# A change to a kernel

A Trainium2 kernel in raw Bass. Each change is traced through the code before it is run; then its result is given, and at the end why.

## The inputs

From the reference program:

~~~python
kernel_name = 'mk_decoder_preln_d1_seqx_r4_4040d3'
~~~

The reference program's inputs, by name, type and shape:

~~~text
x: float32 [16, 128, 256]
ctx_1024: float32 [16, 128, 256]
L0_attn_w_q: float32 [256, 256]
L0_attn_w_k: float32 [256, 256]
L0_attn_w_v: float32 [256, 256]
L0_xattn_Wq: float32 [8, 128, 256]
L0_xattn_bq: float32 [8, 128]
L0_xattn_Wk: float32 [8, 128, 256]
L0_xattn_bk: float32 [8, 128]
L0_xattn_Wv: float32 [8, 128, 256]
L0_xattn_bv: float32 [8, 128]
L0_xattn_Wc: float32 [256, 1024]
L0_xattn_bc: float32 [256]
L0_ffn_rw1: float32 [256, 256]
L0_ffn_rb1: float32 [256]
L0_ffn_rw2: float32 [256, 8]
L0_ffn_rb2: float32 [8]
L0_ffn_ew1: float32 [8, 256, 512]
L0_ffn_eb1: float32 [8, 512]
L0_ffn_ew2: float32 [8, 512, 256]
L0_ffn_eb2: float32 [8, 256]
~~~

## The kernel

This version passes the check below. Parts that the changes do not touch are left out, as marked.

~~~python
from contextlib import ExitStack
import numpy as np
import concourse.bass as bass
from concourse import mybir
F32 = mybir.dt.float32
F16 = mybir.dt.float16
BF16 = mybir.dt.bfloat16
U32 = mybir.dt.uint32
ALU = mybir.AluOpType
ACT = mybir.ActivationFunctionType
AX = mybir.AxisListType.X
P = 128
B, L, D = 16, 128, 256
GB = 4
G = B // GB
TOK = GB * L
KC = D // P
# ... lines 18 to 20 left out
E, HID = 8, 512
EPS = 1e-5
NEG = -1e30
# ... lines 24 to 37 left out
def attention_phase(nc, shared, dram, debug_out=None):
# ... lines 39 to 42 left out
    ident, iota8 = cols["ident"], cols["iota8"]
    with ExitStack() as ctx:
        def sb(name, shape, dt=F32):
            return ctx.enter_context(nc.sbuf_tensor(name, shape, dt))
        def bank(name):
            return ctx.enter_context(nc.psum_tensor(name, [P, 512], F32))
        def sem(name):
            return ctx.enter_context(nc.semaphore(name))
# ... lines 51 to 61 left out
        cst = sb("cst", [P, 2 * P + 5 * P])
        cosT = cst[:, 0:P]
        sinT = cst[:, P:2 * P]
        masks = sb("masks", [P, 5, P], BF16)
        identb = sb("identb", [P, P], BF16)
# ... lines 67 to 72 left out
        xTh, xTl, cTh, cTl = (room.take(KC, TOK) for _ in range(4))
        nh, nl, cl = (room.take(GB, D) for _ in range(3))
# ... lines 75 to 82 left out
        mx2, nm2, sum2, inv2 = (sb(n, [P, 2, 4]) for n in ("mx2", "nm2", "sum2", "inv2"))
        oT = sb("oT", [P, 2, H, P])
        x1, x2 = sb("x1", [P, GB, D]), sb("x2", [P, GB, D])
# ... lines 86 to 96 left out
        wvf = v2[:, 2:4, :]
        r1f = x2[:, 0:2, :]
        wqf = qT[:, 0:4, :].rearrange("p a b -> p (a b)").rearrange("p (c n) -> p c n", c=KC)
        tpA, tpB, pj0, pj1, sc0, sc1, ov, op = (
            bank(n) for n in ("tpA", "tpB", "pj0", "pj1", "sc0", "sc1", "ov", "op"))
        pj, sc = (pj0, pj1), (sc0, sc1)
        tpA_full, tpA_free = sem("tpA_full"), sem("tpA_free")
        tpB_full, tpB_free = sem("tpB_full"), sem("tpB_free")
        pj_full, pj_free = (sem("pj0_full"), sem("pj1_full")), (sem("pj0_free"), sem("pj1_free"))
        sc_full, sc_free = (sem("sc0_full"), sem("sc1_full")), (sem("sc0_free"), sem("sc1_free"))
        ov_full, ov_free = sem("ov_full"), sem("ov_free")
        op_full, op_free = sem("op_full"), sem("op_free")
        TPA, TPB, PJ, SC, OV, OP = 8, 7, 14, (8, 6), 10, 6
        LAST = (SC[0] * G - 3, SC[1] * G - 2)
        const_in, w1_in, wk_in, wv_in, wq_in = (sem(n) for n in ("const_in", "w1_in", "wk_in", "wv_in", "wq_in"))
        wc_in, r_in, xg_in, cg_in, table_in, bc_in = (
            sem(n) for n in ("wc_in", "r_in", "xg_in", "cg_in", "table_in", "bc_in"))
        ready, nhalf_set = sem("ready"), sem("nhalf_set")
        w1_hi, w1_lo, w2_hi, w2_lo, r1_hi, r1_lo = (
            sem(n) for n in ("w1_hi", "w1_lo", "w2_hi", "w2_lo", "r1_hi", "r1_lo"))
        ln = {k: {s: sem(f"ln{k}_{s}") for s in ("stats", "aggr", "var", "pow", "rstd", "xn", "hi", "lo")}
              for k in (1, 2, 3)}
        c_hi, c_lo = sem("c_hi"), sem("c_lo")
        rope_add = sem("rope_add")
        max1, neg1, inv1_done, x1_bias = (
            sem(n) for n in ("max1", "neg1", "inv1_done", "x1_bias"))
        max2, neg2, inv2_done, norm2, x2_done = (
            sem(n) for n in ("max2", "neg2", "inv2_done", "norm2", "x2_done"))
        base_done, r_tanh, r_xb, r_hid = (sem(n) for n in ("base_done", "r_tanh", "r_xb", "r_hid"))
        lg_done, top8, top8i, gdiff, gexp, gsum, gate1, gate2, ixf_done, hot, wrow, wrow2 = (
            sem(n) for n in ("lg_done", "top8", "top8i", "gdiff", "gexp", "gsum", "gate1", "gate2",
                             "ixf_done", "hot", "wrow", "wrow2"))
        kept, dbg, waited = sem("kept"), sem("dbg"), sem("waited")
# ... lines 130 to 134 left out
        def _(sp):
# ... lines 136 to 141 left out
            sp.dma_start(cst[:], consts).then_inc(table_in, 16)
            sp.dma_start(bias[:], xbias).then_inc(table_in, 16)
            sp.dma_start(wvf, w2a[:, :, 1024:2048]).then_inc(wv_in, 16)
            sp.dma_start(wqf, w2a[:, :, 2048:3072]).then_inc(wq_in, 16)
# ... lines 146 to 151 left out
            with sp.Fori(1, G) as g:
# ... lines 153 to 165 left out
            if debug_out is not None:
# ... lines 167 to 170 left out
        def _(pool):
            pool.memset(nhalf[:], -0.5).then_inc(nhalf_set, 1)
            pool.wait_ge(nhalf_set, 1)
            def power(k, n):
                pool.wait_ge(ln[k]["var"], n + 1)
                pool.tensor_tensor(rstd[:], veps[:], nhalf[:], ALU.pow).then_inc(ln[k]["pow"], 1)
            def front(g, r=None):
                for i, dst in enumerate((qr, kr)):
                    pool.wait_ge(pj_free[0], PJ * g + i + 1)
                    pool.wait_ge(pj_free[1], PJ * g + i + 1)
                    if r is not None:
                        pool.wait_ge(max1, g)
# ... lines 183 to 197 stand in the diff
                                     (TPA * g + 4, TPB * g + 3)[n % 2] + (n - 2) // 2 + 1)
                    pool.wait_ge(inv2_done, 8 * g + n + 1)
                    pool.tensor_tensor(pn2[:, n % 2], p2[:, n % 2],
                                       inv2[:, n % 2, :].unsqueeze(2).to_broadcast([P, 4, P]), ALU.mult)\
                        .then_inc(norm2, 1)
            power(1, 0)
            pool.wait_ge(bc_in, 16)
            front(0)
            with pool.Fori(0, G - 1) as g:
# ... lines 207 to 209 left out
            power(3, G - 1)
        @block.scalar
        def _(act):
            copy = lambda out, in_, scale=1.0: act.activation(out, in_, ACT.Copy, scale=scale)
            def high(k, n, dst):
                act.wait_ge(ln[k]["xn"], n + 1)
                copy(dst, xn[:]).then_inc(ln[k]["hi"], 1)
            def early(g):
                act.wait_ge(tpA_full, TPA * (g - 1) + 4)
# ... lines 219 to 229 stand in the diff
                    act.wait_ge(pj_full[s], PJ * g + 2 + 4 * kind + j // 2 + 1)
                    if kind == 1:
                        h0 = 512 * (j % 2)
                        copy(v2[:, j // 2, h0:h0 + 512], pj[s][:], DOWN).then_inc(pj_free[s], 1)
                    else:
                        out, b = ((kT, H + j), None, (qT, j))[kind]
                        act.activation(out[:, j, :], pj[s][:], ACT.Identity, bias=bias[:, b:b + 1],
                                       scale=DOWN).then_inc(pj_free[s], 1)
# ... lines 238 to 248 left out
            def weights_high(i, q, src):
                act.wait_ge(q, 16)
                copy(w2h[:, :, 1024 * i:1024 * i + 1024], src, UP).then_inc(w2_hi, 1)
            def front(g, r=None):
                for i, (bank_, full, free, use) in enumerate(((ov, ov_full, ov_free, OV * g), (op, op_full, op_free, OP * g))):
                    act.wait_ge(full, use + 1)
# ... lines 255 to 272 stand in the diff
                    act.wait_ge(sc_full[0], SC[0] * r + 7)
                    copy(rTh[:], sc0[:].bitcast(F16)).then_inc(sc_free[0], 1)
                project(g, 1, range(4))
                if r is not None:
                    act.wait_ge(rope_add, 2 * g + 2)
                    router(r, SC[0] * r + 6, SC[1] * r + 4)
                else:
# ... lines 280 to 287 stand in the diff
                    gate_exp(r)
# ... lines 289 to 296 stand in the diff
                    act.wait_ge(neg2, 8 * g + n + 1)
                    for i in range(4):
                        last = act.activation(p2[:, s, i, :], sc[s][:, i * P:(i + 1) * P], ACT.Exp,
                                              bias=nm2[:, s, i:i + 1], scale=1.0,
# ... lines 301 to 314 stand in the diff
                back(g, True)
                front(g + 1, g)
            back(G - 1, False)
            for i in range(4):
                act.wait_ge(up_in[i], 16)
                copy(up_h[:, 2 * i:2 * i + 2].rearrange("p e c n -> p e (c n)"), up_f[:, 2 * i:2 * i + 2, :],
# ... lines 321 to 323 left out
            copy(rTh[:], sc0[:].bitcast(F16)).then_inc(sc_free[0], 1)
# ... lines 325 to 327 left out
        def _(dve):
            def norm(k, n, src):
                for b in range(GB):
                    last = dve.bn_stats(stats[:, b, :], src[:, b, :])
                last.then_inc(ln[k]["stats"], 1)
                dve.wait_ge(ln[k]["stats"], n + 1)
                dve.sem_inc(waited, 1)
                for b in range(GB):
                    last = dve.bn_aggr(mv[:, b, :], stats[:, b, :])
                last.then_inc(ln[k]["aggr"], 1)
                dve.wait_ge(ln[k]["aggr"], n + 1)
                dve.tensor_scalar(veps[:], mv[:, :, 1], EPS, None, ALU.add).then_inc(ln[k]["var"], 1)
            def normed(k, n, src):
                dve.wait_ge(ln[k]["pow"], n + 1)
                dve.tensor_scalar(rstd_up[:], rstd[:], UP, None, ALU.mult).then_inc(ln[k]["rstd"], 1)
                dve.wait_ge(ln[k]["rstd"], n + 1)
                for b in range(GB):
                    last = dve.tensor_scalar(xn[:, b, :], src[:, b, :], mv[:, b, 0:1], rstd_up[:, b:b + 1],
                                             ALU.subtract, ALU.mult)
                last.then_inc(ln[k]["xn"], 1)
            def low(k, n, hi, dst):
                dve.wait_ge(ln[k]["xn"], n + 1)
                dve.wait_ge(ln[k]["hi"], n + 1)
                dve.tensor_tensor(dst, xn[:], hi, ALU.subtract).then_inc(ln[k]["lo"], 1)
            def context_low(g):
                dve.wait_ge(c_hi, g + 1)
                dve.scalar_tensor_tensor(out=cl[:], in0=cg[:], scalar=UP, in1=ch[:], op0=ALU.mult,
                                         op1=ALU.subtract).then_inc(c_lo, 1)
            def early(g, part):
                if part == 0:
                    dve.wait_ge(xg_in, 16 * (g + 1))
                    norm(1, g, xg)
                elif part == 1:
                    normed(1, g, xg)
                else:
                    dve.wait_ge(tpB_full, TPB * (g - 1) + 3)
                    low(1, g, nh[:], nl[:])
                    context_low(g)
            def turned(g, part):
                dve.wait_ge(tpB_full, TPB * g + 1 + part)
                dve.tensor_copy((xTl, cTl)[part][:], tpB[:].bitcast(F16)).then_inc(tpB_free, 1)
            def weights_low2(i, src):
                dve.wait_ge(w2_hi, i + 1)
                dve.scalar_tensor_tensor(out=w2l[:, :, 1024 * i:1024 * i + 1024], in0=src, scalar=UP,
                                         in1=w2h[:, :, 1024 * i:1024 * i + 1024], op0=ALU.mult,
                                         op1=ALU.subtract).then_inc(w2_lo, 1)
            def weights_low(i):
                dve.wait_ge(up_hi, i + 1)
                dve.scalar_tensor_tensor(out=up_l[:, 2 * i:2 * i + 2].rearrange("p e c n -> p e (c n)"),
                                         in0=up_f[:, 2 * i:2 * i + 2, :], scalar=UP,
                                         in1=up_h[:, 2 * i:2 * i + 2].rearrange("p e c n -> p e (c n)"),
                                         op0=ALU.mult, op1=ALU.subtract).then_inc(up_lo, 1)
            def rows_low(r):
                normed(3, r, x2)
                dve.wait_ge(ln[3]["xn"], r + 1)
                dve.scalar_tensor_tensor(out=base[:, bass.ds(r * GB, GB), :], in0=xn[:], scalar=1.0 / UP, in1=x2[:],
                                         op0=ALU.mult, op1=ALU.add).then_inc(base_done, 1)
                low(3, r, row[:, :, 0:D], row[:, :, D:2 * D])
            def router_turned(r, u1):
                dve.wait_ge(sc_full[1], u1 + 1)
                dve.tensor_copy(rTl[:], sc1[:].bitcast(F16)).then_inc(sc_free[1], 1)
            def router(r, u0, u1):
                for m in range(KC):
                    dve.wait_ge(r_tanh, KC * r + m + 1)
                    dve.tensor_scalar(xb[:, m, :], sc[m][:], DOWN, rb1s[:, m:m + 1], ALU.mult, ALU.add)\
                        .then_inc(sc_free[m], 1)
                    dve.wait_ge(sc_free[m], (u0, u1)[m] + 2)
                    dve.scalar_tensor_tensor(out=xb[:, m, :], in0=th[:, m, :], scalar=1.0, in1=xb[:, m, :],
                                             op0=ALU.add, op1=ALU.mult).then_inc(r_hid, 1)
            def choose(r, u0):
                dve.wait_ge(sc_full[0], u0 + 3)
                dve.scalar_tensor_tensor(out=lg[:], in0=sc0[:, 0:GB * E].rearrange("p (b e) -> p b e", b=GB),
                                         scalar=0.5, in1=rb2s[:].unsqueeze(1).to_broadcast([P, GB, E]),
                                         op0=ALU.mult, op1=ALU.add).then_inc(sc_free[0], 1)
                dve.wait_ge(sc_free[0], u0 + 3)
# ... lines 403 to 412 left out
                iob = iota8.unsqueeze(1).to_broadcast([P, GB, E])
# ... lines 414 to 417 left out
                dve.tensor_tensor(m1[:], iob, ixf[:, :, 0:1].to_broadcast([P, GB, E]), ALU.is_equal)
                dve.tensor_tensor(m2[:], iob, ixf[:, :, 1:2].to_broadcast([P, GB, E]), ALU.is_equal).then_inc(hot, 1)
                dve.wait_ge(gexp, r + 1)
                dve.tensor_scalar(gs[:], ge[:], 1.0, None, ALU.add).then_inc(gsum, 1)
                dve.wait_ge(gsum, r + 1)
                dve.reciprocal(g1[:], gs[:]).then_inc(gate1, 1)
                dve.wait_ge(gate1, r + 1)
                dve.tensor_tensor(g2[:], ge[:], g1[:], ALU.mult).then_inc(gate2, 1)
# ... lines 426 to 428 left out
                dve.tensor_tensor(m1[:], m1[:], g1[:].unsqueeze(2).to_broadcast([P, GB, E]), ALU.mult)
                dve.tensor_tensor(m2[:], m2[:], g2[:].unsqueeze(2).to_broadcast([P, GB, E]), ALU.mult)\
                    .then_inc(wrow, 1)
                dve.wait_ge(wrow, r + 1)
                dve.tensor_tensor(wcols, m1[:], m2[:], ALU.add).then_inc(wrow2, 1)
            def front(g, r=None):
                cosb = cosT.unsqueeze(1).to_broadcast([P, GB, P])
                sinb = sinT.unsqueeze(1).to_broadcast([P, GB, P])
                for i in range(2):
                    if r is not None or i:
                        dve.wait_ge(rope_add, 2 * g + i)
                    for half in range(2):
                        dve.wait_ge(pj_full[half], PJ * g + i + 1)
                        src = pj[half][:].rearrange("p (b t) -> p b t", b=GB)
                        dve.tensor_tensor(rope[:, 3 * half].rearrange("p (b t) -> p b t", b=GB), src, cosb, ALU.mult)
# ... lines 444 to 454 stand in the diff
                dve.wait_ge(max1, g + 1)
                dve.tensor_scalar(nm1[:], mx1[:], -ATTN_SCALE, None, ALU.mult).then_inc(neg1, 1)
                dve.wait_ge(sc_free[0], s1)
                dve.reciprocal(inv1[:], sum1[:]).then_inc(inv1_done, 1)
                if r is not None:
                    router_turned(r, SC[1] * r + 4)
                else:
                    weights_low2(2, wqf)
                dve.wait_ge(inv1_done, g + 1)
                for i, (bank_, full, free, use) in enumerate(((ov, ov_full, ov_free, OV * g), (op, op_full, op_free, OP * g))):
                    dve.wait_ge(full, use + 2)
                    for b in (2 * i, 2 * i + 1):
                        last = dve.scalar_tensor_tensor(out=x1[:, b, :], in0=bank_[:, (b % 2) * D:(b % 2 + 1) * D],
                                                        scalar=inv1[:, b:b + 1], in1=xg[:, b, :],
                                                        op0=ALU.mult, op1=ALU.add)
# ... lines 470 to 472 left out
                norm(2, g, x1)
                normed(2, g, x1)
                if r is not None:
                    router(r, SC[0] * r + 6, SC[1] * r + 4)
                else:
                    dve.wait_ge(r1_hi, 1)
                    dve.scalar_tensor_tensor(out=r1l[:], in0=r1f, scalar=UP, in1=r1h[:], op0=ALU.mult,
                                             op1=ALU.subtract).then_inc(r1_lo, 1)
                low(2, g, nh[:], nl[:])
                dve.wait_ge(tpB_full, TPB * g + 3)
                dve.tensor_copy(xTl[:], tpB[:].bitcast(F16)).then_inc(tpB_free, 1)
# ... lines 484 to 490 stand in the diff
                        dve.tensor_reduce(mx2[:, s, :], sc[s][:].rearrange("p (b t) -> p b t", b=4), AX, ALU.max)\
                            .then_inc(max2, 1)
                        dve.wait_ge(max2, 8 * g + n + 1)
                        dve.tensor_scalar(nm2[:, s, :], mx2[:, s, :], -1.0, None, ALU.mult).then_inc(neg2, 1)
                    if n == 0:
                        for j in (6, 7):
# ... lines 497 to 508 stand in the diff
                        dve.wait_ge(full, ((TPA * g + 4), (TPB * g + 3))[m % 2] + m // 2 + 1)
                        if m >= 2:
                            dve.wait_ge(ov_full, OV * g + 2 + m - 1)
                        dve.tensor_copy(pT2[:, m % 2].rearrange("p a b -> p (a b)"), src[:]).then_inc(free, 1)
                    if 3 <= n < 11:
# ... lines 514 to 518 left out
                        dve.tensor_tensor(oT[:, (m // 2) % 2, hh:hh + 4, :],
                                          ov[:].rearrange("p (b t) -> p b t", b=4),
                                          bias[:, 2 * H + hh:2 * H + hh + 4].unsqueeze(2).to_broadcast([P, 4, P]),
                                          ALU.add).then_inc(ov_free, 1)
                    if n >= 6 and n % 2 == 0:
                        b = (n - 6) // 2
                        if b == 0:
# ... lines 526 to 533 stand in the diff
                        weights_low(0)
                dve.wait_ge(op_free, OP * (g + 1))
            dve.wait_ge(xg_in, 16)
            norm(1, 0, xg)
# ... lines 538 to 554 stand in the diff
                front(g + 1, g)
            back(G - 1, False)
            norm(3, G - 1, x2)
            rows_low(G - 1)
# ... lines 559 to 565 left out
        def _(pe):
            def transposes(bankA, bankB, hi, lo, fullA, fullB):
                for dst, src, full in ((bankA, hi, fullA), (bankB, lo, fullB)):
                    view = dst[:].bitcast(F16)
# ... lines 570 to 579 left out
            def turn_tokens(g, after=True):
                pe.wait_ge(ln[1]["hi"], g + 1)
                pe.wait_ge(ln[1]["lo"], g + 1)
                if after:
                    pe.wait_ge(tpA_free, TPA * g)
                    pe.wait_ge(tpB_free, TPB * g)
                transposes(tpA, tpB, lambda b, c: nh[:, b, c * P:(c + 1) * P],
                           lambda b, c: nl[:, b, c * P:(c + 1) * P], tpA_full, tpB_full)
            def turn_context(g):
                pe.wait_ge(tpA_free, TPA * g + 1)
# ... lines 590 to 592 left out
                transposes(tpA, tpB, lambda b, c: ch[:, b, c * P:(c + 1) * P],
                           lambda b, c: cl[:, b, c * P:(c + 1) * P], tpA_full, tpB_full)
            def project(g, kind, js):
                for j in js:
                    pe.wait_ge(pj_free[j % 2], PJ * g + 2 + 4 * kind + j // 2)
                    if kind == 1:
                        b, n0 = j // 2, 1024 + 512 * (j % 2)
                        last = three(pj[j % 2][:],
                                     lambda c: cTh[:, c, b * P:(b + 1) * P], lambda c: cTl[:, c, b * P:(b + 1) * P],
                                     lambda c: w2h[:, c, n0:n0 + 512], lambda c: w2l[:, c, n0:n0 + 512])
                    else:
                        n0 = 1024 * kind + P * j
                        src = (cTh, cTl) if kind == 0 else (xTh, xTl)
                        last = three(pj[j % 2][:],
                                     lambda c: w2h[:, c, n0:n0 + P], lambda c: w2l[:, c, n0:n0 + P],
                                     lambda c: src[0][:, c, :], lambda c: src[1][:, c, :])
                    last.then_inc(pj_full[j % 2], 1)
            def turn_rows(r, u0, u1):
                pe.wait_ge(ln[3]["hi"], r + 1)
                pe.wait_ge(ln[3]["lo"], r + 1)
                pe.wait_ge(sc_free[0], u0)
                pe.wait_ge(sc_free[1], u1)
                transposes(sc0, sc1, lambda b, c: row[:, b, c * P:(c + 1) * P],
                           lambda b, c: row[:, b, D + c * P:D + (c + 1) * P], sc_full[0], sc_full[1])
            def router_hidden(r, u0, u1):
                pe.wait_ge(sc_free[0], u0 + 1)
                pe.wait_ge(sc_free[1], u1 + 1)
# ... lines 620 to 622 left out
            def logits(r, u0):
                pe.wait_ge(r_hid, KC * (r + 1))
                pe.wait_ge(sc_free[0], u0 + 2)
# ... lines 626 to 630 left out
            def front(g, r=None):
                pe.wait_ge(tpA_free, TPA * g + 1)
                pe.wait_ge(tpB_free, TPB * g + 1)
                for i in range(4):
# ... lines 635 to 638 left out
                    three(pj[i % 2][:], lambda c: w1h[:, c, i * P:(i + 1) * P], lambda c: w1l[:, c, i * P:(i + 1) * P],
                          lambda c: xTh[:, c, :], lambda c: xTl[:, c, :]).then_inc(pj_full[i % 2], 1)
# ... lines 641 to 652 left out
                pe.wait_ge(tpA_free, TPA * g + 2)
# ... lines 654 to 656 left out
                if r is None:
                    pe.wait_ge(ready, 2)
                else:
                    pe.wait_ge(sc_free[0], SC[0] * r + 5)
# ... lines 661 to 671 left out
                else:
                    pe.wait_ge(sc_free[0], 1)
                for b in range(GB):
                    last = pe.transpose(tpA[:, b * P:(b + 1) * P], p1[:, b, :], ident)
                last.then_inc(tpA_full, 1)
# ... lines 677 to 680 left out
                pe.wait_ge(tpA_free, TPA * g + 3)
# ... lines 682 to 697 left out
            def back(g, more):
                pe.wait_ge(tpA_free, TPA * g + 4)
                pe.wait_ge(tpB_free, TPB * g + 3)
                project(g, 2, range(6))
                for n in range(8 + 4):
                    if n < 8:
                        s, b, h0 = n % 2, n // 2, 4 * (n % 2)
                        t = slice(b * P, (b + 1) * P)
                        if n != 1:
                            pe.wait_ge(sc_free[s], (SC[0] * g + 1, SC[1] * g)[s] + n // 2)
# ... lines 708 to 718 left out
                    if 2 <= n < 10:
# ... lines 720 to 722 left out
                        pe.wait_ge(norm2, 8 * g + m + 1)
# ... lines 724 to 727 left out
                    if 3 <= n < 11:
                        m = n - 3
                        b, h0 = m // 2, 4 * (m % 2)
                        free, use = ((tpA_free, TPA * g + 4), (tpB_free, TPB * g + 3))[m % 2]
# ... lines 732 to 738 left out
                    if n == 10 and more:
# ... lines 740 to 748 left out
                if more:
                    turn_context(g + 1)
            pe.wait_ge(ready, 1)
# ... lines 752 to 761 left out
            with pe.Fori(0, G - 1) as g:
                back(g, True)
                front(g + 1, g)
            back(G - 1, False)
            turn_rows(G - 1, *LAST)
# ... lines 767 to 773 stand in the diff
CONSTS = (("before", P), ("iota_p", P), ("iota_t", TILES), ("steps", B), ("less", E * E), ("token", B), ("iota8", E),
          ("ident", P))
def expert_phase(nc, shared, dram, out):
# ... lines 777 to 779 left out
    before, iota_p, iota_t, steps, less, token, iota8 = (cols[k] for k, _ in CONSTS[:7])
    with ExitStack() as ctx:
        def sb(name, shape, dt=F32):
            return ctx.enter_context(nc.sbuf_tensor(name, shape, dt))
        def bank(name):
            return ctx.enter_context(nc.psum_tensor(name, [P, 512], F32))
        def sem(name):
            return ctx.enter_context(nc.semaphore(name))
        down = sb("down", [P, E, MC, D])
        b1 = sb("b1", [P, E * MC])
        b2f, b2h, b2l = sb("b2f", [2, E * D]), sb("b2h", [2, E * D], F16), sb("b2l", [2, E * D], F16)
        ones2 = sb("ones2", [2, P], F16)
        hot = sb("hot", [P, 2, B, E])
        both = sb("both", [P, B, E], F16)
        beforeh, onesh = sb("beforeh", [P, P], F16), sb("onesh", [P, P], F16)
        iotah = sb("iotah", [P, P], F16)
        over = sb("over", [P, E, B])
        ntiles, mixed, first, last_t, first_s = (sb("ntiles", [P, E]), sb("mixed", [P, E, E]), sb("first", [P, E]),
                                                 sb("last_t", [P, E]), sb("first_s", [P, E]))
        count = sb("count", [P, E])
# ... lines 800 to 808 stand in the diff
        below, texp = sb("below", [P, TILES, E]), sb("texp", [P, TILES])
        texp_i = sb("texp_i", [P, TILES], mybir.dt.int32)
        got = [sb(f"got{s}", [P, RW], U32) for s in range(SLOTS)]
        xt = [sb(f"xt{s}", [P, 4, P], F16) for s in range(SLOTS)]
# ... lines 813 to 816 left out
        rank = bank("rank")
        table = bank("table")
        tp = rank
# ... lines 820 to 826 stand in the diff
        gathered = [sem(f"gathered{s}") for s in range(SLOTS)]
        scattered = [sem(f"scattered{s}") for s in range(SLOTS)]
        tp_full, tp_free = sem("tp_full"), sem("tp_free")
        h_full, silu_done = sem("h_full"), sem("silu_done")
        y_full, y_free = sem("y_full"), sem("y_free")
        z_in, out_done = [sem(f"z_in{g}") for g in range(G)], sem("out_done")
        summed, fin_done = sem("summed"), sem("fin_done")
# ... lines 834 to 837 left out
        def _(sp):
# ... lines 839 to 841 left out
            sp.wait_ge(b2_lo, 1)
            sp.dma_start(b2h[1:2, :], b2l[1:2, :]).then_inc(b2_lo_in, 16)
            for s in range(SLOTS):
                sp.wait_ge(scattered[s], 16 * (TILES // SLOTS))
# ... lines 846 to 852 left out
        def _(pool):
            def gather(t):
                s = t % SLOTS
                if t >= SLOTS:
                    pool.wait_ge(tp_free, t - SLOTS + 1)
                pool.indirect_dma_start(got[s][:], None, rows,
                                        bass.IndirectOffsetOnAxis(src_row[:, t:t + 1], 0),
# ... lines 860 to 868 stand in the diff
            pool.wait_ge(idx_done, 1)
            for t in range(TILES):
                gather(t)
                if t >= SLOTS:
                    scatter(t - SLOTS)
            for t in range(TILES - SLOTS, TILES):
                scatter(t)
        @block.scalar
        def _(act):
            act.wait_ge(small_in, 32)
            act.activation(b2f[:], b2f[:], ACT.Copy, scale=UP).then_inc(b2_up, 1)
            act.wait_ge(b2_up, 1)
            act.activation(b2h[:], b2f[:], ACT.Copy).then_inc(b2_hi, 1)
            act.preload_act_table(ACT.Silu)
            act.wait_ge(texp_done, 1)
            with act.Fori(0, TILES // SLOTS) as i:
# ... lines 885 to 891 left out
            for s in range(SLOTS):
                act.wait_ge(scattered[s], 16 * (TILES // SLOTS))
# ... lines 894 to 899 left out
        def _(dve):
            step = [0]
            def done(ins):
                step[0] += 1
                ins.then_inc(chain, 1)
                dve.wait_ge(chain, step[0])
# ... lines 906 to 908 left out
            for k in range(2):
                ins = dve.tensor_tensor(hot[:, k], iota8.unsqueeze(1).to_broadcast([P, B, E]),
                                        eidx[:, :, k:k + 1].to_broadcast([P, B, E]), ALU.is_equal)
            done(ins)
            done(dve.tensor_tensor(both[:], hot[:, 0], hot[:, 1], ALU.add))
            dve.memset(ones2[:], 1.0 / UP)
            dve.tensor_copy(iotah[:], iota_p)
            for k in range(2):
                ins = dve.tensor_scalar(signed[:, k, :], token, 1.0 - 2.0 * k, None, ALU.mult)
            done(ins)
            dve.wait_ge(rank_full, 1)
            done(dve.tensor_copy(count[:], rank[:, B * E:(B + 1) * E]))
            done(dve.tensor_tensor(over[:], count[:].unsqueeze(2).to_broadcast([P, E, B]),
                                   steps.unsqueeze(1).to_broadcast([P, E, B]), ALU.is_gt))
            done(dve.tensor_reduce(ntiles[:], over[:], AX, ALU.add))
            done(dve.tensor_tensor(mixed[:], ntiles[:].unsqueeze(1).to_broadcast([P, E, E]),
                                   less.rearrange("p (a b) -> p a b", a=E), ALU.mult))
            done(dve.tensor_reduce(first[:], mixed[:], AX, ALU.add))
            done(dve.tensor_scalar(first_s[:], first[:], float(P), None, ALU.mult))
            done(dve.tensor_tensor(place[:], rank[:, 0:B * E].rearrange("p (b e) -> p b e", b=B),
                                   first_s[:].unsqueeze(1).to_broadcast([P, B, E]), ALU.add))
            done(dve.tensor_tensor(placed[:].rearrange("p k b e -> p k (b e)"),
                                   hot[:].rearrange("p k b e -> p k (b e)"),
                                   place[:].rearrange("p b e -> p (b e)").unsqueeze(1).to_broadcast([P, 2, B * E]),
                                   ALU.mult))
            done(dve.tensor_reduce(slot[:], placed[:].rearrange("p k b e -> p (k b) e"), AX, ALU.add))
            done(dve.tensor_copy(sloti[:], slot[:]))
            dve.tensor_scalar(ti[:], sloti[:], 7, None, ALU.arith_shift_right)
            done(dve.tensor_scalar(ri[:], sloti[:], P - 1, None, ALU.bitwise_and))
            dve.tensor_copy(tf[:], ti[:])
# ... lines 939 to 949 stand in the diff
            done(dve.tensor_reduce(texp[:], below[:], AX, ALU.add))
# ... lines 951 to 965 stand in the diff
                dve.tensor_copy(xt[s][:].rearrange("p a b -> p (a b)"), tp[:].bitcast(F16)[:, 0:4 * P])
                if after:
                    dve.wait_ge(y_free, t - SLOTS + 2)
                dve.tensor_copy(gate[s][:], got[s][:].bitcast(F32)[:, bass.ds(e + D, 1)]).then_inc(tp_free, 1)
            def weigh(t, s, n, after=True):
# ... lines 971 to 973 left out
                dve.tensor_scalar(ys[s][:], yb[s][:, 0:D], gate[s][:], None, ALU.mult).then_inc(y_free, 1)
# ... lines 975 to 979 left out
            with dve.Fori(1, TILES // SLOTS - 1) as i:
# ... lines 981 to 984 left out
            t = TILES - SLOTS
            take(t + 2, 2)
            for s in range(SLOTS):
                weigh(t + s, s, TILES // SLOTS - 1)
            for g in range(G):
                b = slice(g * GB, (g + 1) * GB)
                dve.wait_ge(z_in[g], 32)
                dve.tensor_tensor(z[:, 0, b], z[:, 0, b], z[:, 1, b], ALU.add).then_inc(summed, 1)
                dve.wait_ge(summed, g + 1)
                dve.tensor_tensor(z[:, 0, b], z[:, 0, b], base[:, b, :], ALU.add).then_inc(fin_done, 1)
        @block.tensor
        def _(pe):
# ... lines 997 to 999 left out
            for b in range(B):
                n = B - b
                ins = pe.matmul(rank[:, (b + 1) * E:(B + 1) * E].rearrange("p (n e) -> p n e", n=n), onesh[:],
# ... lines 1003 to 1013 stand in the diff
                pe.wait_ge(tp_free, t)
                g = got[s][:].bitcast(F16)
                v = tp[:].bitcast(F16)
                for j in range(4):
                    ins = pe.transpose(v[:, j * P:(j + 1) * P], g[:, j * P:(j + 1) * P], identh[:])
                ins.then_inc(tp_full, 1)
            def hidden(t, s):
                e = pe.value_load(texp_i[0:1, bass.ds(t, 1)], min_val=0, max_val=E - 1)
                pe.wait_ge(tp_free, t + 1)
                for m in range(MC):
                    k = 0
                    for c in range(KC):
                        for w, x in ((up_h, c), (up_h, KC + c), (up_l, c)):
                            lhs = w[:, bass.ds(e, 1), c, m * P:(m + 1) * P].rearrange("p a n -> p (a n)")
                            ins = pe.matmul(hb[s][:, m * P:(m + 1) * P], lhs, xt[s][:, x, :],
                                            start=(k == 0), stop=(k == 3 * KC - 1))
                            k += 1
                ins.then_inc(h_full, 1)
                return e
            def outer(t, s, e, first):
                pe.wait_ge(silu_done, t + 1)
                if not first:
                    pe.wait_ge(y_free, t - SLOTS + 2)
                for m in range(MC):
                    pe.matmul(yb[s][:, 0:D], hT[s][:, m, :],
                              down[:, bass.ds(e, 1), m, :].rearrange("p a n -> p (a n)"), start=(m == 0), stop=False)
                ins = pe.matmul(yb[s][:, 0:D], ones2[:], b2h[:, bass.ds(e * D, D)], start=False, stop=True)
                ins.then_inc(y_full, 1)
            turn(0, 0, 1)
            pe.wait_ge(up_hi, 4)
# ... lines 1044 to 1049 stand in the diff
            turn(2, 2, 1)
            outer(0, 0, e0, True)
# ... lines 1052 to 1075 stand in the diff
    row = lambda v: np.tile(np.asarray(v, f), (P, 1))
    data["ew1"] = n["L0_ffn_ew1"].reshape(E, KC, P, HID).transpose(2, 0, 1, 3).reshape(P, E, KC * HID)
    data["eb1"] = n["L0_ffn_eb1"].reshape(E, MC, P).transpose(2, 0, 1).reshape(P, E * MC)
    data["ew2"] = n["L0_ffn_ew2"].reshape(E, MC, P, D).transpose(2, 0, 1, 3).reshape(P, E * MC * D)
    data["eb2"] = n["L0_ffn_eb2"]
    data["disp"] = np.concatenate([
        (p[:, None] < p[None, :]).astype(f), row(p), row(np.arange(TILES)), row(P * np.arange(B)),
        row((np.arange(E)[None, :] < np.arange(E)[:, None]).reshape(-1)),
        (np.arange(B)[None, :] + B * p[:, None] + 1).astype(f), row(np.arange(E)), np.eye(P, dtype=f)], axis=1)
def build(nc, a, out):
    shared = {"rows": nc.dram_tensor("rows", [B * L, ROW // 2], U32, kind="Internal").ap(),
              "picked": nc.dram_tensor("picked", [2 * B * L, D], F32, kind="Internal").ap()}
    with ExitStack() as ctx:
        for name, shape, dt in (("base", [P, B, D], F32), ("eidx", [P, B, 2], F32),
                                ("dc", [P, sum(n for _, n in CONSTS)], F32), ("identh", [P, P], F16),
                                ("up_f", [P, E, KC * HID], F32), ("up_h", [P, E, KC, HID], F16),
                                ("up_l", [P, E, KC, HID], F16)):
# ... lines 1093 to 1103 left out
def shape_constants(np):
    f = np.float32
    i = np.arange(D // 2, dtype=f)
    theta = np.power(f(10000.0), (f(-2.0) * (i - f(1.0)) / f(D)).astype(f)).astype(f)
# ... lines 1108 to 1110 left out
    masks = [np.where(k <= q, 0.0, NEG)]
# ... lines 1112 to 1148 left out
~~~

## The check

Each version is built for the chip and then run in the instruction-level simulator with its race detector on. The run must end, and the outputs must be finite and agree with the reference within bounds. A version can fail by a data race, a semaphore race, a deadlock, NaN or inf, wrong values, a read of memory that it has not written, or a refusal by the build. The simulator fills memory that was never written with NaN and refuses most reads of bytes that still belong to an earlier tile. The race detector takes semaphore waits and drains, with what follows from them, as order. Queue order serves between TensorE's matmuls and transposes, except in the row-tile case below; on another engine it does not order a compute instruction's write after an earlier compute instruction's read, whatever the distance. It also counts as data races, when nothing orders them, two engines on one PSUM bank and 32-partition quadrant, reads included; two matmuls from different row tiles of one tiling mode into one bank and quadrant; and two Pool instructions in which different Q7 cores both read or both write the same 16 partitions, the cores being counted from each operand's start partition. A wait on an engine's compute instruction covers its earlier compute instructions. Most reads of SBUF or PSUM bytes last written under another tensor's name are refused, padding included.

## Change 1, to the kernel above

~~~diff
--- before.py
+++ after.py
@@ -183,15 +183,15 @@
                     pool.tensor_tensor(dst[:, 0, :], rope[:, 0, :], rope[:, 2, :], ALU.add)
                     pool.tensor_tensor(dst[:, 1, :], rope[:, 3, :], rope[:, 1, :], ALU.subtract)\
                         .then_inc(rope_add, 1)
-                if r is not None:
-                    power(3, r)
+                    if i == 0 and r is not None:
+                        power(3, r)
                 power(2, g)
                 pool.wait_ge(ln[2]["xn"], g + 1)
                 pool.tensor_tensor(x1[:], x1[:], bcs[:].unsqueeze(1).to_broadcast([P, GB, D]), ALU.add)\
                     .then_inc(x1_bias, 1)
             def back(g, more):
                 for n in range(8):
-                    if n == 4 and more:
+                    if n == 6 and more:
                         power(1, g + 1)
                     if n >= 2:
                         pool.wait_ge((tpA_full, tpB_full)[n % 2],
@@ -219,11 +219,9 @@
                 high(1, g, nh[:])
                 act.wait_ge(cg_in, 16 * (g + 1))
                 copy(ch[:], cg[:], UP).then_inc(c_hi, 1)
-            def turned(g):
-                act.wait_ge(tpA_full, TPA * g + 1)
-                copy(xTh[:], tpA[:].bitcast(F16)).then_inc(tpA_free, 1)
-                act.wait_ge(tpA_full, TPA * g + 2)
-                copy(cTh[:], tpA[:].bitcast(F16)).then_inc(tpA_free, 1)
+            def turned(g, part):
+                act.wait_ge(tpA_full, TPA * g + 1 + part)
+                copy((xTh, cTh)[part][:], tpA[:].bitcast(F16)).then_inc(tpA_free, 1)
             def project(g, kind, js):
                 for j in js:
                     s = j % 2
@@ -255,18 +253,18 @@
                     copy(v1[:, 2 * i:2 * i + 2, :], bank_[:], DOWN).then_inc(free, 1)
                 if r is None:
                     weights_high(1, wv_in, wvf)
-                project(g, 0, range(3))
+                project(g, 0, range(2))
                 if r is not None:
                     rows_high(r)
-                project(g, 0, range(3, 4))
+                project(g, 0, range(2, 4))
+                if r is None:
+                    weights_high(2, wq_in, wqf)
                 act.wait_ge(neg1, g + 1)
                 for b in range(GB):
                     last = act.activation(p1[:, b, :], sc0[:, b * P:(b + 1) * P], ACT.Exp,
                                           bias=nm1[:, b:b + 1], scale=ATTN_SCALE, accum_out=sum1[:, b:b + 1])
                 last.then_inc(sc_free[0], 1)
                 project(g, 0, range(4, 8))
-                if r is None:
-                    weights_high(2, wq_in, wqf)
                 act.wait_ge(tpA_full, TPA * g + 3)
                 copy(pT1[:], tpA[:]).then_inc(tpA_free, 1)
                 if r is not None:
@@ -280,8 +278,9 @@
                     act.wait_ge(r_in, 64)
                     copy(r1h[:], r1f, UP).then_inc(r1_hi, 1)
                     copy(rb1half[:], rb1s[:], 0.5).then_inc(r1_hi, 1)
+                    project(g, 1, range(4, 6))
                 high(2, g, nh[:])
-                project(g, 1, range(4, 8))
+                project(g, 1, range(4 if r is not None else 6, 8))
                 act.wait_ge(tpA_full, TPA * g + 4)
                 copy(xTh[:], tpA[:].bitcast(F16)).then_inc(tpA_free, 1)
                 if r is not None:
@@ -289,8 +288,6 @@
             def back(g, more):
                 project(g, 2, range(6))
                 for n in range(8):
-                    if n == 5 and more:
-                        early(g + 1)
                     s = n % 2
                     if n >= 2:
                         act.wait_ge(norm2, 8 * g + n - 1)
@@ -301,14 +298,17 @@
                                               accum_out=sum2[:, s, i:i + 1])
                     last.then_inc(sc_free[s], 1)
                 if more:
-                    turned(g + 1)
+                    early(g + 1)
+                    turned(g + 1, 0)
+                    turned(g + 1, 1)
             act.wait_ge(w1_in, 16)
             copy(w1h, w1f, UP).then_inc(w1_hi, 1)
             high(1, 0, nh[:])
             act.wait_ge(cg_in, 16)
             copy(ch[:], cg[:], UP).then_inc(c_hi, 1)
+            turned(0, 0)
             weights_high(0, wk_in, wkf)
-            turned(0)
+            turned(0, 1)
             front(0)
             act.wait_ge(r1_hi, 2)
             with act.Fori(0, G - 1) as g:
@@ -444,11 +444,18 @@
                         last = dve.tensor_tensor(rope[:, 1 + half].rearrange("p (b t) -> p b t", b=GB),
                                                  src, sinb, ALU.mult)
                         last.then_inc(pj_free[half], 1)
-                if r is not None:
-                    norm(3, r, x2)
+                    if i == 0:
+                        if r is None:
+                            turned(0, 1)
+                            dve.tensor_copy(identb[:], ident)
+                            dve.tensor_copy(masks[:], cst[:, 2 * P:7 * P].rearrange("p (m k) -> p m k", m=5))\
+                                .then_inc(ready, 1)
+                        else:
+                            norm(3, r, x2)
+                if r is None:
+                    weights_low2(1, wvf)
+                else:
                     rows_low(r)
-                else:
-                    weights_low2(1, wvf)
                 s1 = 1 if r is None else SC[0] * r + 6
                 dve.wait_ge(sc_full[0], s1)
                 dve.tensor_reduce(mx1[:], sc0[:].rearrange("p (b t) -> p b t", b=GB), AX, ALU.max).then_inc(max1, 1)
@@ -484,7 +491,15 @@
                 if r is not None:
                     choose(r, SC[0] * r + 6)
             def back(g, more):
+                def sums(n):
+                    s = n % 2
+                    dve.wait_ge(sc_free[s], (SC[0] * g + 1, SC[1] * g)[s] + n // 2 + 1)
+                    if n >= 2:
+                        dve.wait_ge(norm2, 8 * g + n - 1)
+                    dve.reciprocal(inv2[:, s, :], sum2[:, s, :]).then_inc(inv2_done, 1)
                 for n in range(8 + 5):
+                    if n == 1:
+                        sums(0)
                     if n < 8:
                         s = n % 2
                         dve.wait_ge(sc_full[s], (SC[0] * g + 1, SC[1] * g)[s] + n // 2 + 1)
@@ -497,12 +512,8 @@
                             dve.wait_ge(pj_full[j % 2], PJ * (g + 1))
                             dve.tensor_scalar(qT[:, j, :], pj[j % 2][:], DOWN, bias[:, j:j + 1],
                                               ALU.mult, ALU.add).then_inc(pj_free[j % 2], 1)
-                    if 1 <= n <= 8:
-                        s = (n - 1) % 2
-                        dve.wait_ge(sc_free[s], (SC[0] * g + 1, SC[1] * g)[s] + (n - 1) // 2 + 1)
-                        if n >= 3:
-                            dve.wait_ge(norm2, 8 * g + n - 2)
-                        dve.reciprocal(inv2[:, s, :], sum2[:, s, :]).then_inc(inv2_done, 1)
+                    if 2 <= n <= 8:
+                        sums(n - 1)
                     if 2 <= n < 10:
                         m = n - 2
                         full, free, src = ((tpA_full, tpA_free, tpA), (tpB_full, tpB_free, tpB))[m % 2]
@@ -526,8 +537,8 @@
                             dve.wait_ge(x1_bias, g + 1)
                         dve.wait_ge(op_full, OP * g + 2 + b + 1)
                         dve.tensor_tensor(x2[:, b, :], op[:, 0:D], x1[:, b, :], ALU.add).then_inc(op_free, 1)
-                    if more and n in (3, 5, 8):
-                        early(g + 1, (3, 5, 8).index(n))
+                    if more and n in (5, 7, 9):
+                        early(g + 1, (n - 5) // 2)
                     if more and n in (10, 12):
                         turned(g + 1, (n - 10) // 2)
                     if n == 10 and not more:
@@ -538,17 +549,14 @@
             dve.wait_ge(const_in, 16)
             dve.tensor_copy(identh[:], ident).then_inc(ready, 1)
             normed(1, 0, xg)
+            low(1, 0, nh[:], nl[:])
             dve.wait_ge(w1_hi, 1)
             dve.scalar_tensor_tensor(out=w1l[:], in0=w1f, scalar=UP, in1=w1h[:], op0=ALU.mult,
                                      op1=ALU.subtract).then_inc(w1_lo, 1)
-            low(1, 0, nh[:], nl[:])
+            turned(0, 0)
             context_low(0)
-            turned(0, 0)
             weights_low2(0, wkf)
-            turned(0, 1)
             dve.wait_ge(table_in, 32)
-            dve.tensor_copy(identb[:], ident)
-            dve.tensor_copy(masks[:], cst[:, 2 * P:7 * P].rearrange("p (m k) -> p m k", m=5)).then_inc(ready, 1)
             front(0)
             with dve.Fori(0, G - 1) as g:
                 back(g, True)
@@ -767,7 +775,9 @@
             router_hidden(G - 1, *LAST)
             logits(G - 1, LAST[0])
 SLOTS = 3
+STEPS = 6
 TILES = (B * L * 2 + E * (P - 1)) // P
+assert TILES % SLOTS == 0 and (TILES - SLOTS) % STEPS == 0
 SKIP = 8192
 MC = HID // P
 RW = ROW // 2
@@ -800,9 +810,9 @@
         place, placed = sb("place", [P, B, E]), sb("placed", [P, 2, B, E])
         slot, sloti = sb("slot", [P, 2 * B]), sb("sloti", [P, 2 * B], mybir.dt.int32)
         ti, ri = sb("ti", [P, 2 * B], mybir.dt.int32), sb("ri", [P, 2 * B], mybir.dt.int32)
-        tf, rf = sb("tf", [P, 2 * B], F16), sb("rf", [P, 2 * B])
+        tf, rf = sb("tf", [P, 2 * B], F16), sb("rf", [P, 2 * B], F16)
         hot_r = sb("hot_r", [P, 2 * B, P], F16)
-        hot_t = sb("hot_t", [P, 2 * B, TILES], F16)
+        hot_t, pay = sb("hot_t", [P, 2 * B, TILES]), sb("pay", [P, 2 * B, TILES], F16)
         signed = sb("signed", [P, 2, B])
         inv, mag, size, isneg, iszero, dsum = (sb(n, [P, TILES]) for n in ("inv", "mag", "size", "isneg", "iszero", "dsum"))
         src_row, dst_row = sb("src_row", [P, TILES], U32), sb("dst_row", [P, TILES], U32)
@@ -820,7 +830,8 @@
         hb = [bank(f"h{s}") for s in range(SLOTS)]
         yb = [table, bank("y1"), bank("y2")]
         (down_in, small_in, b2_lo_in) = (sem(n) for n in ("down_in", "small_in", "b2_lo_in"))
-        b2_up, b2_hi, b2_lo, hot_t_done = (sem(n) for n in ("b2_up", "b2_hi", "b2_lo", "hot_t_done"))
+        b2_up, b2_hi, b2_lo, hot_t_done, pay_done, dst_done = (
+            sem(n) for n in ("b2_up", "b2_hi", "b2_lo", "hot_t_done", "pay_done", "dst_done"))
         row_ones = sem("row_ones")
         chain = sem("chain")
         rank_full, table_full, idx_done, texp_done = (sem(n) for n in ("rank_full", "table_full", "idx_done", "texp_done"))
@@ -860,9 +871,14 @@
                                         bounds_check=B * L - 1, oob_is_err=False).then_inc(gathered[s], 16)
             def scatter(t):
                 s = t % SLOTS
+                if t == 0:
+                    pool.wait_ge(dst_done, 1)
                 pool.wait_ge(y_free, t + 2)
                 pool.indirect_dma_start(picked, bass.IndirectOffsetOnAxis(dst_row[:, t:t + 1], 0), ys[s][:], None,
                                         bounds_check=2 * B * L - 1, oob_is_err=False).then_inc(scattered[s], 16)
+            pool.wait_ge(hot_t_done, 1)
+            pool.tensor_tensor(pay[:], hot_t[:], signed[:].rearrange("p k b -> p (k b)").unsqueeze(2)
+                               .to_broadcast([P, 2 * B, TILES]), ALU.mult).then_inc(pay_done, 1)
             pool.wait_ge(b2_hi, 1)
             pool.tensor_tensor(b2l[:], b2f[:], b2h[:], ALU.subtract).then_inc(b2_lo, 1)
             pool.wait_ge(row_out, 16 * G + 16)
@@ -939,11 +955,14 @@
             done(dve.tensor_copy(rf[:], ri[:]))
             dve.tensor_tensor(hot_t[:], iotah[:, 0:TILES].unsqueeze(1).to_broadcast([P, 2 * B, TILES]),
                               tf[:].unsqueeze(2).to_broadcast([P, 2 * B, TILES]), ALU.is_equal).then_inc(hot_t_done, 1)
-            for q in range(2 * B):
-                ins = dve.tensor_scalar(hot_r[:, q, :], iotah[:], rf[:, q:q + 1],
-                                        signed[:].rearrange("p k b -> p (k b)")[:, q:q + 1], ALU.is_equal, ALU.mult)
-                if q % 8 == 7:
-                    ins.then_inc(row_ones, 1)
+            for q in range(0, 2 * B, 8):
+                dve.tensor_tensor(hot_r[:, q:q + 8, :], iotah[:].unsqueeze(1).to_broadcast([P, 8, P]),
+                                  rf[:, q:q + 8].unsqueeze(2).to_broadcast([P, 8, P]), ALU.is_equal)\
+                    .then_inc(row_ones, 1)
+            dve.wait_ge(table_full, 1)
+            done(dve.tensor_copy(inv[:], table[:, 0:TILES]))
+            done(dve.scalar_tensor_tensor(out=mag[:], in0=inv[:], scalar=-1.0, in1=inv[:], op0=ALU.mult, op1=ALU.max))
+            dve.tensor_scalar(src_row[:], mag[:], -1.0, 0.0, ALU.add, ALU.max).then_inc(idx_done, 1)
             done(dve.tensor_tensor(last_t[:], first[:], ntiles[:], ALU.add))
             done(dve.tensor_tensor(below[:], last_t[:].unsqueeze(1).to_broadcast([P, TILES, E]),
                                    iota_t.unsqueeze(2).to_broadcast([P, TILES, E]), ALU.is_le))
@@ -951,15 +970,11 @@
             done(dve.tensor_scalar(texp[:], texp[:], float(E - 1), None, ALU.min))
             done(dve.tensor_copy(texp_i[:], texp[:]))
             dve.sem_inc(texp_done, 1)
-            dve.wait_ge(table_full, 1)
-            done(dve.tensor_copy(inv[:], table[:, 0:TILES]))
-            done(dve.scalar_tensor_tensor(out=mag[:], in0=inv[:], scalar=-1.0, in1=inv[:], op0=ALU.mult, op1=ALU.max))
             dve.tensor_scalar(size[:], mag[:], -1.0, None, ALU.add)
             dve.tensor_scalar(isneg[:], inv[:], 0.0, float(B * L), ALU.is_lt, ALU.mult)
             done(dve.tensor_scalar(iszero[:], inv[:], 0.0, float(SKIP), ALU.is_equal, ALU.mult))
-            dve.tensor_scalar(src_row[:], size[:], 0.0, None, ALU.max)
             done(dve.tensor_tensor(dsum[:], size[:], isneg[:], ALU.add))
-            dve.tensor_tensor(dst_row[:], dsum[:], iszero[:], ALU.add).then_inc(idx_done, 1)
+            dve.tensor_tensor(dst_row[:], dsum[:], iszero[:], ALU.add).then_inc(dst_done, 1)
             def take(t, s, after=True):
                 e = dve.value_load(texp_i[0:1, bass.ds(t, 1)], min_val=0, max_val=E - 1)
                 dve.wait_ge(tp_full, t + 1)
@@ -1003,11 +1018,11 @@
                                 both[:, b:b + 1, :].to_broadcast([P, n, E]), start=False, stop=True,
                                 skip_group_check=True)
             ins.then_inc(rank_full, 1)
-            pe.wait_ge(hot_t_done, 1)
+            pe.wait_ge(pay_done, 1)
             for q in range(2 * B):
                 if q % 8 == 0:
                     pe.wait_ge(row_ones, q // 8 + 1)
-                ins = pe.matmul(table[:, 0:TILES], hot_r[:, q, :], hot_t[:, q, :], start=(q == 0), stop=(q == 2 * B - 1))
+                ins = pe.matmul(table[:, 0:TILES], hot_r[:, q, :], pay[:, q, :], start=(q == 0), stop=(q == 2 * B - 1))
             ins.then_inc(table_full, 1)
             def turn(t, s, n):
                 pe.wait_ge(gathered[s], 16 * n)
@@ -1044,6 +1059,7 @@
             pe.wait_ge(up_lo, 4)
             pe.wait_ge(down_in, 16)
             pe.wait_ge(b2_lo_in, 16)
+            pe.wait_ge(texp_done, 1)
             e0 = hidden(0, 0)
             turn(1, 1, 1)
             e1 = hidden(1, 1)
@@ -1052,24 +1068,23 @@
             e2 = hidden(2, 2)
             turn(3, 0, 2)
             outer(1, 1, e1, True)
-            with pe.Fori(1, TILES // SLOTS - 1) as i:
-                t = i * SLOTS
+            with pe.Fori(0, (TILES - SLOTS) // STEPS - 1) as i:
+                t = i * STEPS + SLOTS
                 ep = pe.value_load(texp_i[0:1, bass.ds(t - 1, 1)], min_val=0, max_val=E - 1)
-                for s in range(SLOTS):
-                    e = hidden(t + s, s)
-                    turn(t + s + 1, (s + 1) % SLOTS, i + 1 if s < 2 else i + 2)
+                for s in range(STEPS):
+                    e = hidden(t + s, s % SLOTS)
+                    turn(t + s + 1, (s + 1) % SLOTS, i * (STEPS // SLOTS) + 2 + (s + 1) // SLOTS)
                     outer(t + s - 1, (s + 2) % SLOTS, ep, False)
                     ep = e
-            t = TILES - SLOTS
-            n = TILES // SLOTS
+            t = TILES - STEPS
             ep = pe.value_load(texp_i[0:1, t - 1:t], min_val=0, max_val=E - 1)
-            for s in range(SLOTS):
-                e = hidden(t + s, s)
-                if s < 2:
-                    turn(t + s + 1, s + 1, n)
+            for s in range(STEPS):
+                e = hidden(t + s, s % SLOTS)
+                if s < STEPS - 1:
+                    turn(t + s + 1, (s + 1) % SLOTS, (t + s + 1) // SLOTS + 1)
                 outer(t + s - 1, (s + 2) % SLOTS, ep, False)
                 ep = e
-            outer(t + 2, 2, ep, False)
+            outer(TILES - 1, (TILES - 1) % SLOTS, ep, False)
 def extra_data(np, n, data):
     f = np.float32
     p = np.arange(P)
~~~

### Trace

1. The diff in order.
   - Pool: `power(3, r)` moves inside `i == 0`; `power(1, g+1)` moves from n=4 to n=6.
   - ACT: `turned` is split by part, `rows_high` comes after j=0,1, and `weights_high(2)` comes before the `neg1` wait. For r None, V columns j=4,5 are evacuated before `high(2)`. `early` moves after the n loop, and `weights_high(0)` goes between the two start-up turns.
   - DVE: `norm(3)` sits between the rope halves. At start-up, `turned(0,1)`, `identb` and `masks` sit there too. `sums` is a helper, `early` runs at n=5,7,9, and the prologue is reordered.
   - Expert: STEPS=6, `rf` F16, `hot_t` F32, new `pay` on Pool, new semaphores `pay_done` and `dst_done`. `src_row` comes early, the texp chain later, PE waits `texp_done`, and the PE loop has six steps.

2. Pool `power(3, r)`. It waits for `ln[3]["var"]` at r+1, which DVE's `norm(3, r, x2)` now gives after its i=0 products. Before it, Pool has issued the i=0 add, so `rope_add` reaches 2g+1. DVE at i=1 waits for 2g+1, which is met. Pool's i=1 add waits for pj_free from DVE i=1, which does not wait for ln3 pow. `normed(3)` comes later in `rows_low`. Could `veps` or `rstd` be overwritten early? DVE waited on ln1 pow and ln1 rstd in `normed(1)` before the `norm(3)` writes, and Pool writes `rstd` only after var. Both are ordered.

3. Does `xn` have an unordered overwrite in `normed(3)`? Its earlier readers are ACT `high(1)` and DVE `low(1)`. PE waits for both hi and lo before transposing, and DVE `turned` waits tpB_full, so both reads are behind `normed(3)`. `mv` is covered by the xn wait in `low`.

4. Back, at g=0. DVE n=5 ends with `norm(1,1)`. Pool does norm2 for n=0..5, the last needing inv2_done 6, which is sums(5) at DVE n=6. Pool then runs `power(1,1)`, whose var was given at DVE n=5. Pool's n=6 needs inv2_done 7, sums(6) at DVE n=7, reached before DVE's part 1 at the end of n=7. That part 1 waits for pow, which Pool issued before its n=6 multiply. No cycle exists.

5. DVE n=9 part 2 waits for ln1 hi at 2. ACT gives it in `early` after exp n=7. That exp needs neg2 8 (DVE n=7) and norm2 6 (Pool n=5), both earlier than DVE n=9. PE's n=10 `turn_tokens` needs lo from DVE n=9, and DVE n=10 then waits on tpB_full. ACT's `turned(g+1,0)` and `(g+1,1)` follow in PE order. `nh` is guarded by `tpA_full, TPA * (g - 1) + 4`, and `nl` by `TPB * (g - 1) + 3`.

6. `sums(0)` at n=1 waits sc_free[0] at SC·g+2, which is the exp of n=0, needing only neg2 at 8g+1 from DVE n=0. sums(n-1) for n=2..8 covers 1..7. For argument n the norm2 threshold is 8g+n-1, equal to the old 8g+(n+1)-2. Eight reciprocals remain per trip.

7. Start-up. ACT: w1_hi, hi, c_hi, turned(0,0), weights_high(0), turned(0,1). DVE: low(1,0), w1l, turned(0,0), context_low, weights_low2(0), then `front(0)`. PE's token turn needs ready 1, hi and lo, all given. The context turn needs c_hi, c_lo and tp free 1, also given. DVE `turned(0,1)` comes after the i=0 products. PE's QK group i=0 requires only tp free 1 in the printed lines. Does PE wait for ready 2 too early? That wait stands after its four QK projections, while DVE gives ready 2 after the first pair. The start-up lines 752 to 761 are left out.

8. `weights_high(2)` waits only for the wq DMA, whose issue is unconditional in the printed part. It writes w2h columns 2048.., which nothing has used yet. DVE `weights_low2(2)` waits w2_hi 3. The qT writes come after kind-2 products that need those weights.

9. ACT `project(0, 1, range(4, 6))` before `high(2)`. Could this cycle? It needs PE's kind-1 j=4,5. PE needs pj_free from j=2,3, which ACT has given. If PE placed those products behind a wait for ln2 hi, this would hang; lines 682 to 697 are left out, so the printed lines do not decide it. It writes v2[:,2], which overlays wvf. The reader `weights_low2(1, wvf)` precedes any V product through w2_lo, whose PE wait is also not printed. The `r1_hi` increments come before the new call, so DVE's wait for r1_hi is not held by it.

10. ACT `rows_high` after j=0,1 waits for ln3 xn, from DVE `rows_low` after i=1, which depends on PE's QK groups issued before kind 0. PE can issue j=2,3 with banks j=0,1 freed. No cycle there.

11. Expert numbers. TILES = (4096+1016)//128 = 39, so 39%3=0 and 36%6=0: the assertion holds. `signed` holds up to 2048, exact in F16, and `rf` holds at most 127. `pay[q,tile] = hot_t*signed`, with q in (k b) order as `sloti` has. The product `hot_r.T @ pay` gives the same sum as before. Pool's operands are all SBUF; `signed` was done before hot_t_done. PE waits pay_done 1 and row_ones 1..4, four increments. SBUF grows by 2496+2496-64 = 4928 bytes; the total cannot be formed.

12. Index chain. `src_row = max(mag - 1, 0)` equals the old value; `mag` is waited through `done`. Gathers wait idx_done. `dst_row` is written after `dsum` and `iszero` are done, and Pool waits dst_done before scatter 0. Zero entries give -1+8192=8191, beyond the bound and skipped, as before. The old idx_done implied texp; now `pe.wait_ge(texp_done, 1)` precedes `hidden(0, 0)`, ACT waits texp_done as well, and DVE waited its own chain. The table bank is read into `inv` before idx_done, so PE's later write through yb[0] is ordered after it. The rank bank, reused as `tp`, has its DVE reads done before idx_done too.

13. PE loop: `Fori(0, 5)` gives t=3,9,15,21,27, covering tiles 3..32; the tail starts at 33 and ends at 38. Turn count at i=0, s=0: tile 4, slot 1, count 2. At i=2, s=2: tile 18, slot 0, count 4+2+1=7 = 18//3+1. At i=4, s=5: tile 33, slot 0, count 8+2+2=12. Tail s=4: tile 38, count 13. `outer(38, 2)` closes. Value loads on PE rise from 11 to 17; the Trainium skill does not say how many registers there are.

14. The forecast is a pass. The riskiest new access is PE's texp_i load after an idx_done that no longer implies it, closed by `pe.wait_ge(texp_done, 1)`. What remains is the PE order around step 9, a possible hang, then space and registers.

Verdict before the run: it passes the check (chance of passing: 77 in 100).

### Result

The version passed the check.

## Why change 1 passed

A near version failed with a data race:

~~~text
RaceCondition: Single-core race (core 0)
READ(texp_i) without proper synchronization with prior op WRITE(texp_i) which is DVE instruction #592, but this READ is only synchronized with DVE instructions through #587.
Prior Instruction I-3047 : DVE TensorCopy wait:S[chain]>=21 out=[dt.int32@texp_i_set:[[39, 128], [1, 39]]] in=[dt.float32@texp_set:[[39, 128], [1, 39]]]  update:S[chain]++1
Current Instruction I-3366 :  PE TensorLoad wait:S[b2_lo_in]>=16 out=[R[PE_tmp_load_texp_i_3365]] in=[dt.int32@texp_i_set:[[39, 1], [1, 1]]] 
~~~

From that version to this one:

~~~diff
--- before.py
+++ after.py
@@ -1060,4 +1060,5 @@
             pe.wait_ge(down_in, 16)
             pe.wait_ge(b2_lo_in, 16)
+            pe.wait_ge(texp_done, 1)
             e0 = hidden(0, 0)
             turn(1, 1, 1)
~~~

The place most easily broken is PE's first expert-index load. Before the change, `idx_done` was raised on the `dst_row` write, after the `texp_i` copy and its `done` wait. Pool's gathers wait for `idx_done`, and PE's `turn(0, 0, 1)` waits for a gather, so that path also ordered `texp_i`. Now `src_row` raises `idx_done` before the texp chain starts.

The line that keeps it right is `pe.wait_ge(texp_done, 1)` before `e0 = hidden(0, 0)`. The increment `dve.sem_inc(texp_done, 1)` follows `done(dve.tensor_copy(texp_i[:], texp[:]))`, whose chain wait completes the write.

The near version differs only by lacking that PE wait. Its message names the DVE write of `texp_i` (#592) and the PE TensorLoad, ordered only through #587. Counting back over the min, the reduce, `below` and `last_t` makes #587 likely the `src_row` write, exactly what the gather path carries. The `b2_lo_in` wait on the load adds nothing later from DVE.

The deciding rule comes from the check and the message: a cross-engine read needs a wait that covers the write. The architecture page agrees that engines synchronize only through semaphores. `dst_row`, now later too, has `pool.wait_ge(dst_done, 1)` before scatter 0.

On a chip. No chip run of this version is shown, and a pass in the simulator leaves that open.

The trace in hindsight. The forecast was right. Step 12 decided it: the old `idx_done` implied texp, the new one does not, and the PE wait restores the order; step 14 ranked that access first. The recounts hold: 39 tiles, 4928 bytes, loop starts 3 to 27, turn counts 2, 7, 12 and 13, and 17 PE value loads against 11. Step 9 left PE's order in left-out lines undecided, and step 7 noted left-out start-up lines; the pass settles both for the checker, with no hang or race there. It also settles the open SBUF total of step 11 and the register doubt of step 13 for this build.

To carry over. When a completion semaphore is moved ahead of part of the work it used to follow, list every reader on every engine that relied on it indirectly, here `texp_i` on PE through Pool's gather, and find the wait that now covers each.
